# A change to a kernel

A Trainium2 kernel in Tile. Each change is traced through the code before it is run; then its result is given, and at the end why.

## The inputs

From the reference program:

~~~python
kernel_name = 'mk_xattn_seq_d2_seqx_r4_660aa7'
~~~

The reference program's inputs, by name, type and shape:

~~~text
x: float32 [16, 256, 256]
ctx_1024: float32 [16, 256, 256]
mask_BxS2_bf1: bool [16, 256]
L0_xattn_Wq: float32 [256, 256]
L0_xattn_Wk: float32 [256, 256]
L0_xattn_Wv: float32 [256, 256]
L0_xattn_Wo: float32 [256, 256]
L0_xattn_g_q: float32 [256]
L0_xattn_g_c: float32 [256]
L0_xattn_g_out: float32 [256]
L1_xattn_ln1_g: float32 [256]
L1_xattn_ln1_b: float32 [256]
L1_xattn_sa_wq: float32 [256, 256]
L1_xattn_sa_bq: float32 [256]
L1_xattn_sa_wk: float32 [256, 256]
L1_xattn_sa_bk: float32 [256]
L1_xattn_sa_wv: float32 [256, 256]
L1_xattn_sa_bv: float32 [256]
L1_xattn_sa_wo: float32 [256, 256]
L1_xattn_sa_bo: float32 [256]
L1_xattn_ln2_g: float32 [256]
L1_xattn_ln2_b: float32 [256]
L1_xattn_ca_wq: float32 [256, 256]
L1_xattn_ca_bq: float32 [256]
L1_xattn_ca_wk: float32 [256, 256]
L1_xattn_ca_bk: float32 [256]
L1_xattn_ca_wv: float32 [256, 256]
L1_xattn_ca_bv: float32 [256]
L1_xattn_ca_wo: float32 [256, 256]
L1_xattn_ca_bo: float32 [256]
L1_xattn_ln3_g: float32 [256]
L1_xattn_ln3_b: float32 [256]
L1_xattn_fc1_w: float32 [256, 1024]
L1_xattn_fc1_b: float32 [1024]
L1_xattn_fc2_w: float32 [1024, 256]
L1_xattn_fc2_b: float32 [256]
~~~

## The kernel

This version passes the check below. Parts that the changes do not touch are left out, as marked.

~~~python
from contextlib import ExitStack
import concourse.bass as bass
import concourse.tile as tile
from concourse import mybir
from concourse.masks import make_identity
from concourse._compat import with_exitstack
F32 = mybir.dt.float32
U8 = mybir.dt.uint8
I32 = mybir.dt.int32
AF = mybir.ActivationFunctionType
ALU = mybir.AluOpType
AX = mybir.AxisListType
P = 128
B, S, D = 16, 256, 256
H, HD = 16, 16
FF = 1024
NC = S // P
KC = D // P
NT = H // 4
SCALE = HD ** -0.5
EPS_RMS = 1e-6
EPS_LN = 1e-5
BIG = 2.0 ** 66
SUM_HIGH = 1e20
N_ATT = 3 * B
ORDER = [int(n) for n in "000001010102210210210121021012210101021212122222"]
Y_LIVE = 8
PT_LIVE = 6
(V_GQ, V_GC, V_G1, V_B1, V_G2, V_B2, V_G3, V_B3, V_FC1B, V_QK) = (
    0, 2, 4, 6, 8, 10, 12, 14, 16, 24,
)
NVEC = 32
(R_SAV, R_CAV, R_SAO, R_CAO, R_FC2, R_GOUT) = range(0, 6 * D, D)
NROW = 6 * D
SWAP = [(i // HD) * HD + (i + HD // 2) % HD for i in range(32)]
@with_exitstack
def xattn_kernel(
# ... lines 38 to 40 left out
    y: bass.AP,
    xt: bass.AP,
    yt: bass.AP,
    mask: bass.AP,
    w0: list,
    w0_o: bass.AP,
    sa: list,
    sa_o: bass.AP,
    ca: list,
    ca_o: bass.AP,
    fc1: bass.AP,
    fc2: bass.AP,
    vecs: bass.AP,
    rows: bass.AP,
# ... lines 55 to 57 left out
):
    nc = tc.nc
    const = ctx.enter_context(tc.tile_pool(name="const", bufs=1))
    small = ctx.enter_context(tc.tile_pool(name="small", bufs=4))
    work = tc.alloc_tile_pool(name="work", bufs=2)
    def ctile(shape, name, dtype=F32):
        return const.tile(shape, dtype, tag=name, name=name)
    ident = ctile([P, P], "ident")
    make_identity(nc, ident)
    cur = ctile([P, B * NC, D], "cur")
    def rows_of(b):
        return cur[:, NC * b : NC * b + NC, :]
    ys = {}
    xTs = {}
    yTs = {}
    def load_x(b):
        xTs[b] = work.tile([P, KC, S], F32, tag="xT", name=f"xT{b}", bufs=3)
        nc.sync.dma_start(out=xTs[b], in_=xt[b].rearrange("(k p) s -> p k s", p=P))
        nc.sync.dma_start(out=rows_of(b), in_=x[b].rearrange("(c p) d -> p c d", p=P))
    def load_y(b):
        yTs[b] = work.tile([P, KC, S], F32, tag="yT", name=f"yT{b}", bufs=Y_LIVE)
        nc.sync.dma_start(out=yTs[b], in_=yt[b].rearrange("(k p) s -> p k s", p=P))
        ys[b] = work.tile([P, NC, D], F32, tag="y", name=f"y{b}", bufs=3)
        nc.sync.dma_start(out=ys[b], in_=y[b].rearrange("(c p) d -> p c d", p=P))
    def load(b):
        load_x(b)
        load_y(b)
    def load_w(t, aps, eng):
        at = 0
        for a in aps:
            m = a.shape[1]
            eng.dma_start(out=t[:, :, at : at + m], in_=a.rearrange("(k p) n -> p k n", p=P))
            at += m
    vec = ctile([P, NVEC + 2], "vec")
    nc.scalar.dma_start(out=vec, in_=vecs)
    w0_sb = ctile([P, KC, 3 * D], "w0")
    load_w(w0_sb[:, :, : 2 * D], w0[:2], nc.scalar)
    load_x(0)
    load_y(0)
    mask_u8 = ctile([P, B * NC], "mask_u8", U8)
    w0o_sb = ctile([P, KC, D], "w0o")
    sa_sb = ctile([P, KC, 3 * D], "sa")
    sao_sb = ctile([P, KC, D], "sao")
    ca_sb = ctile([P, KC, 3 * D], "ca")
    cao_sb = ctile([P, KC, D], "cao")
    fc1_sb = ctile([P, KC, FF], "fc1")
    fc2_sb = ctile([P, FF // P, D], "fc2")
    nhalf = ctile([P, NC], "nhalf")
    nc.gpsimd.memset(nhalf, -0.5)
    turn_sb = ctile([P, 2 * S], "turn")
    cos_t, sin_t = turn_sb[:, 0:S], turn_sb[:, S : 2 * S]
    parity = [vec[:, NVEC + i : NVEC + i + 1] for i in range(2)]
    bias_sb = ctile([P, NROW], "bias")
    rope_sb = ctile([P, NC, 2, HD], "rope")
    seen = ctile([P, 2, 2 * H], "seen")
    nc.gpsimd.memset(seen, 0.0)
    dram = ctx.enter_context(tc.tile_pool(name="dram", bufs=2, space=bass.MemoryType.DRAM))
    vas = [ctile([P, NC, H, 32], f"va_{i}") for i in range(2)]
    psS = tc.alloc_tile_pool(name="psS", bufs=2, space=bass.MemoryType.PSUM)
    psA = tc.alloc_tile_pool(name="psA", bufs=1, space=bass.MemoryType.PSUM)
    psD = tc.alloc_tile_pool(name="psD", bufs=3, space=bass.MemoryType.PSUM)
    def dense_ps():
        return psD.tile([P, 512], F32, tag="d", name="d")
    mask01 = ctile([P, B * NC], "mask01")
    pads = []
    for i in range(2):
        pads.append([ctile([P, 32], f"pad{i}_{j}") for j in range(2)])
        nc.gpsimd.memset(pads[i][0], 0.0)
    zeros = work.tile([P, 512], F32, tag="inv", name="zeros")
    nc.gpsimd.memset(zeros, 0.0)
    qk_bias = ctile([P, 4, KC], "qk_bias")
    fb1 = ctile([P, FF // P], "fb1")
    def fold_bias(items):
        ps = dense_ps()
        for k in range(KC):
            for j, (t, at, vcol) in enumerate(items):
                nc.tensor.matmul(
                    ps[32 * j : 32 * j + 32, :D],
                    lhsT=vec[:, vcol + k : vcol + k + 1].to_broadcast([P, 32]),
                    rhs=t[:, k, at : at + D],
                    start=(k == 0), stop=(k == KC - 1), skip_group_check=True,
                )
        sb = work.tile([P, 2 * D], F32, tag="a", name="fold")
        nc.scalar.copy(sb[:, :D], ps[:, :D])
        hop = dram.tile([4, D], F32, tag="fold", name="fold_hop")
        nc.sync.dma_start(out=hop, in_=sb[0:P:32, :D])
        return hop
    def fold_back(hop):
        cols = small.tile([P, 4, KC], F32, tag="cols", name="cols")
        nc.sync.dma_start(
            out=cols.rearrange("p j t -> p (j t)"),
            in_=hop.rearrange("j (m p) -> p (j m)", p=P),
        )
        return cols
    qk_cols = vec[:, V_QK : V_QK + 8].rearrange("p (n t) -> p n t", t=KC)
    def fold_sa(cols):
        nc.vector.tensor_tensor(qk_bias[:, 0:2], cols[:, 0:2], qk_cols[:, 0:2], ALU.add)
    def fold_ca(cols):
        nc.vector.tensor_tensor(qk_bias[:, 2], cols[:, 0], qk_cols[:, 2], ALU.add)
        nc.vector.tensor_copy(qk_bias[:, 3], qk_cols[:, 3])
    def fold_fc1(cols):
        nc.vector.tensor_tensor(
            fb1.rearrange("p (j t) -> p j t", t=KC), cols,
            vec[:, V_FC1B : V_FC1B + FF // P].rearrange("p (j t) -> p j t", t=KC), ALU.add,
        )
    def fold_v():
        ps = dense_ps()
        for k in range(KC):
            for j in range(0, P, 32):
                nc.tensor.matmul(
                    ps[j : j + 32, :D],
                    lhsT=vec[:, V_B1 + k : V_B1 + k + 1].to_broadcast([P, 32]),
                    rhs=sa_sb[:, k, 2 * D : 3 * D],
                    start=(k == 0), stop=(k == KC - 1), skip_group_check=True,
                )
        row = bias_sb[:, R_SAV : R_SAV + D]
        nc.vector.tensor_tensor(row, ps[:, :D], row, ALU.add)
    def fold_gain(w, cols, vcol, chunks=range(KC), eng=nc.vector):
        for k in chunks:
            eng.tensor_scalar(
                w[:, k, cols], w[:, k, cols], vec[:, vcol + k : vcol + k + 1], None, ALU.mult
            )
    def inv_sqrt(src, eps, tag, r=None):
        if r is None:
            r = small.tile([P, NC], F32, tag=f"r_{tag}", name=f"r_{tag}")
        nc.gpsimd.tensor_scalar(r, src, eps, None, ALU.add)
        nc.gpsimd.tensor_tensor(r, r, nhalf, ALU.pow)
        return r
    def mean_squares(src, tag):
        ms = small.tile([P, NC], F32, tag=f"ms_{tag}", name=f"ms_{tag}")
        for c in range(NC):
            sq = work.tile([P, D], F32, tag="sq", name="sq", bufs=1)
            nc.vector.scalar_tensor_tensor(
                sq, src[:, c, :], 1.0 / D, src[:, c, :], ALU.mult, ALU.mult,
                accum_out=ms[:, c : c + 1],
            )
        return ms
    def ln_stats(src):
        st = small.tile([P, NC, 6], F32, tag="bst", name="bst")
        mv = small.tile([P, NC, 2], F32, tag="bmv", name="bmv")
        for c in range(NC):
            nc.vector.bn_stats(st[:, c, :], src[:, c, :])
            nc.vector.bn_aggr(mv[:, c, :], st[:, c, :])
        return mv, inv_sqrt(mv[:, :, 1], EPS_LN, "ln")
    def ln_apply(src, mv, r, pool):
        xn = pool.tile([P, NC, D], F32, tag="xn", name="xn")
        for c in range(NC):
            nc.vector.tensor_scalar(
                xn[:, c, :], src[:, c, :], mv[:, c, 0:1], r[:, c : c + 1],
                ALU.subtract, ALU.mult,
            )
        return xn
    def turned(src, name, pool, tag, bufs):
        ps = dense_ps()
        for c in range(NC):
            for k in range(KC):
                nc.tensor.transpose(
                    ps[:, k * S + c * P : k * S + (c + 1) * P],
                    src[:, c, k * P : (k + 1) * P], ident,
                )
        t = pool.tile([P, KC, S], F32, tag=tag, name=name, bufs=bufs)
        nc.scalar.copy(t.rearrange("p k s -> p (k s)"), ps)
        return t
    def add_bias(t, row):
        nc.gpsimd.tensor_tensor(
            t, t, bias_sb[:, row : row + D].unsqueeze(1).to_broadcast([P, NC, D]), ALU.add
        )
    def by_feature(src, w, at, ts=range(KC)):
        ps = dense_ps()
        for t in ts:
            for k in range(KC):
                for j in range(0, P, 32):
                    nc.tensor.matmul(
                        ps[j : j + 32, t * S : (t + 1) * S],
                        lhsT=w[:, k, at + t * P + j : at + t * P + j + 32], rhs=src[:, k, :],
                        start=(k == 0), stop=(k == KC - 1), skip_group_check=True,
                    )
        return ps.rearrange("p (t s) -> p t s", s=S)
    def by_token(src, w, at):
        ps = dense_ps()
        for c in range(NC):
            for k in range(KC):
                for j in range(0, P, 32):
                    nc.tensor.matmul(
                        ps[j : j + 32, c * D : (c + 1) * D],
                        lhsT=src[:, k, c * P + j : c * P + j + 32], rhs=w[:, k, at : at + D],
                        start=(k == 0), stop=(k == KC - 1), skip_group_check=True,
                    )
        return ps.rearrange("p (c d) -> p c d", d=D)
    class Att:
        def __init__(self, i):
            self.i = i
            self.layer = ORDER[i]
            self.b = ORDER[:i].count(self.layer)
            self.causal = self.layer == 1
            self.w = (w0_sb, sa_sb, ca_sb)[self.layer]
            self.w_o = (w0o_sb, sao_sb, cao_sb)[self.layer]
            self.x = rows_of(self.b)
            self.va = vas[i % 2]
            if self.causal:
                self.blocks = [[(0, 0)], [(0, 1), (1, 1)], [(1, 0)]]
                self.parts = [[(0, 0)], [(0, 1)], [(1, 1), (1, 0)]]
            else:
                self.blocks = [[(t, kc)] for t in range(KC) for kc in range(NC)]
                self.parts = self.blocks
            self.pts = {}
        def stats_x(self):
            self.pad = pads[self.b % 2]
            self.rx = self.pad[0][:, :NC]
            inv_sqrt(mean_squares(self.x, "x"), EPS_RMS, "x", self.rx)
        def stats_y(self):
            self.ry = inv_sqrt(mean_squares(ys.pop(self.b), "y"), EPS_RMS, "y")
            self.sy = small.tile([P, NC], F32, tag="sy", name="sy")
            nc.gpsimd.tensor_scalar(self.sy, self.ry, SCALE, 1.0, ALU.mult, ALU.mult)
        def stats(self):
            if self.layer == 0:
                self.stats_x()
                self.stats_y()
            else:
                self.mv, self.r = ln_stats(self.x)
        def spread(self):
            self.rq = work.tile([P, S], F32, tag="rq", name="rq")
            ps = psA.tile([P, 2, S], F32, tag="A", name="A").rearrange("p i s -> p (i s)")
            for c in range(NC):
                for j in range(0, P, 32):
                    nc.tensor.matmul(
                        ps[j : j + 32, c * P : (c + 1) * P],
                        lhsT=self.rx[:, c : c + 1].to_broadcast([P, 32]), rhs=ident,
                        start=True, stop=True, skip_group_check=True,
                    )
            nc.scalar.copy(self.rq, ps[:, :S])
        def send(self):
            if self.layer == 0 and self.i > 1:
                nc.vector.transpose(self.pad[1], self.pad[0])
                self.rq_hop = dram.tile([S], F32, tag="rq", name="rq_hop")
                for c in range(NC):
                    nc.sync.dma_start(
                        out=self.rq_hop[c * P : (c + 1) * P].rearrange("(g j) -> g j", j=32),
                        in_=self.pad[1][c:P:32],
                    )
        def receive(self):
            if self.layer == 0 and self.i > 1:
                self.rq = work.tile([P, S], F32, tag="rq", name="rq")
                nc.sync.dma_start(out=self.rq, in_=self.rq_hop.partition_broadcast(P))
        def norm(self):
            if self.layer > 0:
                self.xn = ln_apply(self.x, self.mv, self.r, work)
        def keep(self):
            if self.layer > 0:
                add_bias(self.x, R_SAO if self.layer == 1 else R_CAO)
        def turn(self):
            if self.layer == 0:
                self.hT = xTs.pop(self.b)
            else:
                self.hT = turned(self.xn, "hT", work, "hT", 2)
            self.kvT = self.hT if self.layer == 1 else yTs[self.b]
        def rotated(self, ps, n):
            bias = qk_bias[:, 2 * (self.layer - 1) + n, :]
            a = work.tile([P, KC, S], F32, tag="a", name="a")
            for t in range(KC):
# ... lines 318 to 320 left out
            u = work.tile([P, KC, S], F32, tag="u", name="u", bufs=1)
# ... lines 322 to 324 left out
            for t, table in ((a, cos_t), (u, sin_t)):
                nc.vector.tensor_tensor(
                    t, t, table.unsqueeze(1).to_broadcast([P, KC, S]), ALU.mult
                )
            return a, u
        def q(self):
            ps = by_feature(self.hT, self.w, 0)
            self.qm = work.tile([P, KC, 2, S], F32, tag="qm", name="qm", bufs=2)
            if self.layer == 0:
                rq = self.rq.unsqueeze(1).to_broadcast([P, KC, S])
                for i in range(2):
                    nc.vector.scalar_tensor_tensor(
# ... lines 337 to 339 left out
            a, u = self.rotated(ps, 0)
            nc.vector.tensor_tensor(a, a, u, ALU.add)
            for i in range(2):
                nc.vector.tensor_scalar(self.qm[:, :, i, :], a, parity[i], None, ALU.mult)
        def first_qk(self):
            self.qm = work.tile([P, KC, 2, S], F32, tag="qm", name="qm", bufs=2)
            self.kT = work.tile([P, KC, S], F32, tag="kT", name="kT", bufs=2)
# ... lines 347 to 356 left out
        def k(self):
            ps = by_feature(self.kvT, self.w, D)
            self.kT = work.tile([P, KC, S], F32, tag="kT", name="kT", bufs=2)
            if self.layer > 0:
                a, u = self.rotated(ps, 1)
                nc.vector.tensor_tensor(self.kT, a, u, ALU.add)
            else:
                nc.scalar.copy(self.kT, ps)
# ... lines 365 to 387 left out
        def scores(self, n):
# ... lines 389 to 393 left out
            pss = [psS.tile([P, 2, 512], F32, tag="S", name="S") for g in range(2)]
# ... lines 395 to 405 left out
            for ps in pss:
                pt = work.tile([P, 2, 512], F32, tag="pt", name="pt", bufs=PT_LIVE)
# ... lines 408 to 420 left out
        def values(self, n):
            for unit in self.parts[n]:
                self.value(*unit)
        def value(self, t, kc):
# ... lines 425 to 429 left out
            if first:
                self.av = psA.tile([P, 2, S], F32, tag="A", name="A")
# ... lines 432 to 439 left out
            if final and t == 0:
                self.av_sb = work.tile([P, KC, 2, S], F32, tag="av", name="av")
                self.sums = work.tile([P, 2, 2 * H], F32, tag="sums", name="sums")
                self.oT = work.tile([P, KC, S], F32, tag="oT", name="oT")
                self.hop = dram.tile([KC, 2, P, S], F32, tag="hop", name="hop")
                self.take(t, nc.scalar.copy)
        def take(self, t, copy):
            av = self.av_sb[:, t]
            copy(av, self.av)
            nc.sync.dma_start(out=self.hop[t].rearrange("i p q -> p i q"), in_=av)
        def end(self, copy=nc.vector.tensor_copy):
            self.take(1, copy)
            heads = self.hop.rearrange("t i (r e) q -> (t i r) e q", e=32)
            nc.sync.dma_start(
                out=self.sums[:, 0],
                in_=heads[:, HD, :].rearrange("g (a b) -> g a b", b=2 * H),
            )
            for t in range(KC):
                nc.sync.dma_start(out=self.oT[:, t], in_=heads[8 * t : 8 * t + 8, :HD])
        def invert(self, beside=lambda: None):
# ... lines 460 to 463 left out
            hop = dram.tile([KC, 8, S], F32, tag="inv", name="inv_hop")
# ... lines 465 to 468 left out
            self.inv = work.tile([P, KC, S], F32, tag="inv", name="inv")
# ... lines 470 to 473 left out
        def divide(self):
            nc.gpsimd.tensor_tensor(seen, seen, self.sums, ALU.add)
            nc.vector.tensor_tensor(self.oT, self.oT, self.inv, ALU.mult)
        def project(self):
            res = by_token(self.oT, self.w_o, 0)
            if self.layer == 0:
                self.s0 = work.tile([P, NC, D], F32, tag="s0", name="s0")
                nc.vector.tensor_tensor(self.s0, res, self.x, ALU.add)
                self.ro = inv_sqrt(mean_squares(self.s0, "o"), EPS_RMS, "o")
            else:
                nc.vector.tensor_tensor(self.x, res, self.x, ALU.add)
        def finish(self):
            if self.layer == 0:
                for c in range(NC):
                    nc.vector.scalar_tensor_tensor(
                        self.x[:, c, :], self.s0[:, c, :], self.ro[:, c : c + 1],
                        bias_sb[:, R_GOUT : R_GOUT + D], ALU.mult, ALU.mult,
                    )
    atts = {}
    def att(i):
        if 0 <= i < N_ATT:
            return atts.setdefault(i, Att(i))
        return None
    def do(i, *names):
        a = att(i)
        for name in names:
            if a is not None:
                getattr(a, name)()
# ... lines 502 to 505 left out
    def up_a(i, j):
        return fc1_sb[:, j, i * H1 : (i + 1) * H1]
    def down_b(j, l):
        return fc2_sb[:, 4 * j : 4 * j + 4, l * H2 : (l + 1) * H2]
    def combine():
        s1, s2, s4 = up_s
        t1, t2, t4 = down_t
        for o, a, b, op in (
            (s1, up_a(1, 0), up_a(1, 1), ALU.add),
            (s2, s1, up_a(0, 0), ALU.subtract),
            (up_a(1, 0), up_a(0, 0), up_a(1, 0), ALU.subtract),
            (s4, up_a(0, 1), s2, ALU.subtract),
            (t1, down_b(0, 1), down_b(0, 0), ALU.subtract),
            (t2, down_b(1, 1), t1, ALU.subtract),
            (down_b(0, 1), down_b(1, 1), down_b(0, 1), ALU.subtract),
            (t4, down_b(1, 0), t2, ALU.subtract),
        ):
            nc.gpsimd.tensor_tensor(o, a, b, op)
            yield
    class Mlp:
        def __init__(self, g, pool):
            self.g, self.pool = g, pool
            self.a = {}
            self.xs = [rows_of(2 * g + i) for i in range(2)]
        def stats(self):
            self.st = [ln_stats(x) for x in self.xs]
        def norm(self):
            self.xns = [ln_apply(x, *st, self.pool) for x, st in zip(self.xs, self.st)]
        def keep(self):
            for x in self.xs:
                add_bias(x, R_FC2)
        def turn(self, copy=nc.scalar.copy):
            self.hT = self.pool.tile([P, KC, 2, S], F32, tag="qm", name="hT3")
            for i, xn in enumerate(self.xns):
                ps = dense_ps()
                for c in range(NC):
                    for k in range(KC):
                        nc.tensor.transpose(
                            ps[:, k * S + c * P : k * S + (c + 1) * P],
                            xn[:, c, k * P : (k + 1) * P], ident,
                        )
                copy(self.hT[:, :, i, :], ps.rearrange("p (k s) -> p k s", s=S))
        def mix(self, tag="av"):
            b = self.hT
            if tag == "av":
                ts = self.pool.tile([P, 4, S], F32, tag=tag, name="ts")
                self.ts = [ts[:, i] for i in range(4)]
            else:
                pairs = [self.pool.tile([P, 2, S], F32, tag=tag, name="ts") for _ in range(2)]
# ... lines 555 to 561 left out
        def up_product(self, n, banks, a, b, first):
            for c in range(4):
                nc.tensor.matmul(
                    banks[c // 2][:, (c % 2) * S : (c % 2 + 1) * S],
                    lhsT=a[:, c * P : (c + 1) * P], rhs=b,
                    start=(first and c % 2 == 0), stop=True, skip_group_check=True,
                )
        def half(self, i, j, tag=None):
            if tag is not None:
                t = self.pool.tile([P, 4, S], F32, tag=tag, name=f"g{i}{j}")
                return [t[:, 0:2], t[:, 2:4]]
            if i == 0:
                return [
                    self.pool.tile([P, 2, S], F32, tag="yT", name=f"g{i}{j}", bufs=Y_LIVE)
                    for _ in range(2)
                ]
            t = self.pool.tile([P, 4, S], F32, tag="pt", name=f"g{i}{j}", bufs=PT_LIVE)
            return [t[:, 0:2], t[:, 2:4]]
        def keep_sum(self, i, j, banks):
            self.a[i, j] = self.half(i, j)
            for t, ps in zip(self.a[i, j], banks):
                nc.scalar.copy(t.rearrange("p c s -> p (c s)"), ps)
        def add_sum(self, i, j, banks):
            for t, ps in zip(self.a[i, j], banks):
                f = t.rearrange("p c s -> p (c s)")
                nc.vector.tensor_tensor(f, f, ps, ALU.add)
        def keep_or_add(self, i, j, banks):
            (self.add_sum if (i, j) in self.a else self.keep_sum)(i, j, banks)
        def gelu(self, i, j):
            banks = self.X if (i, j) == (0, 1) else None
            for c in range(4):
                t = self.a[i, j][c // 2][:, c % 2]
                src = t if banks is None else banks[c // 2][:, (c % 2) * S : (c % 2 + 1) * S]
                f = 4 * j + c
                nc.scalar.activation(t, src, AF.Gelu_apprx_tanh, bias=fb1[:, f : f + 1])
        def up(self, n):
            b, ts = self.hT, getattr(self, "ts", None)
            if n == 1:
                self.X = psS.tile([P, 2, 512], F32, tag="S", name="upX")
                self.X = [self.X[:, i] for i in range(2)]
                self.up_product(1, self.X, up_a(0, 0), b[:, 0, 0], True)
                self.keep_or_add(0, 0, self.X)
            elif n == 5:
                self.Z = psS.tile([P, 2, 512], F32, tag="S", name="upZ")
                self.Z = [self.Z[:, i] for i in range(2)]
                self.up_product(5, self.Z, up_s[0], ts[0], True)
                self.keep_sum(1, 1, self.Z)
            elif n == 6:
                self.up_product(6, self.X, up_s[1], ts[1], False)
                self.keep_sum(1, 0, self.X)
            elif n == 2:
                w = [dense_ps() for _ in range(2)]
                self.up_product(2, w, up_a(0, 1), b[:, 1, 0], True)
                self.keep_or_add(0, 0, w)
            elif n == 7:
# ... lines 617 to 624 left out
        def ups(self, *steps):
            for n in steps:
                if isinstance(n, tuple):
                    self.gelu(*n)
                else:
                    self.up(n)
        def sum_a(self, n, tags=(None, None)):
# ... lines 632 to 635 left out
            x, y, op = {
                1: (self.a[1, 0], self.a[1, 1], ALU.add),
                2: (self.s[1], self.a[0, 0], ALU.subtract),
                3: (self.a[0, 0], self.a[1, 0], ALU.subtract),
# ... lines 640 to 643 left out
        def down_product(self, ps, a, b, first):
            for c in range(NC):
                for f in range(4):
                    nc.tensor.matmul(
                        ps[:, c, :], lhsT=a[f // 2][:, f % 2, c * P : (c + 1) * P],
                        rhs=b[:, f, :], start=(first and c == 0 and f == 0), stop=True,
                        skip_group_check=True,
                    )
        def quarter(self, i, l):
            cols = slice(l * H2, (l + 1) * H2)
            return self.res[i][:, :, cols], self.xs[i][:, :, cols]
        def down(self, n):
            def bank(pool, tag):
                t = pool.tile([P, 512], F32, tag=tag, name=tag)
                return t[:, : NC * H2].rearrange("p (c d) -> p c d", d=H2)
            def begin(i, l, ps):
                res, x = self.quarter(i, l)
                nc.vector.tensor_tensor(res, ps, x, ALU.add)
            def end(i, l, ps):
                res, _ = self.quarter(i, l)
                nc.vector.tensor_tensor(res, res, ps, ALU.add)
            def store(i, l=None):
                cols = slice(0, D) if l is None else slice(l * H2, (l + 1) * H2)
                nc.sync.dma_start(
                    out=out[2 * self.g + i].rearrange("(c p) d -> p c d", p=P)[:, :, cols],
                    in_=self.res[i][:, :, cols],
                )
            last = self.g == B // 2 - 1
            if n == 1:
                self.res = [
                    self.pool.tile([P, NC, D], F32, tag="s0", name="res") for _ in range(2)
                ]
                if last:
                    self.X = psS.tile([P, 2, 512], F32, tag="S", name="downX")
                    self.X = self.X[:, 0, : NC * H2].rearrange("p (c d) -> p c d", d=H2)
                else:
                    self.X = bank(psA, "A")
                self.down_product(self.X, self.a[0, 0], down_b(0, 0), True)
                begin(0, 0, self.X)
            elif n == 5:
                self.Z = psS.tile([P, 2, 512], F32, tag="S", name="downZ")
                self.Z = self.Z[:, 0, : NC * H2].rearrange("p (c d) -> p c d", d=H2)
                self.down_product(self.Z, self.s[1], down_t[0], True)
                begin(1, 1, self.Z)
            elif n == 6:
                self.down_product(self.X, self.s[2], down_t[1], False)
                begin(0, 1, self.X)
            elif n == 2:
                w = bank(psD, "d")
                self.down_product(w, self.a[0, 1], down_b(1, 0), True)
                end(0, 0, w)
            elif n == 7:
# ... lines 696 to 703 left out
            elif n == 4:
                self.down_product(self.X, self.a[1, 1], down_t[2], False)
                begin(1, 0, self.X)
                store(1, 0 if last else None)
    rows_good = ctile([1, 1], "rows_good", I32)
    def count():
        good = small.tile([P, 1], F32, tag="good", name="good", bufs=1)
        nc.vector.tensor_scalar(seen, seen, SUM_HIGH, None, ALU.is_le)
        nc.vector.tensor_reduce(good, seen.rearrange("p a b -> p (a b)"), AX.X, ALU.min)
        ones = small.tile([P, 1], F32, tag="ones", name="ones", bufs=1)
        nc.vector.memset(ones, 1.0)
        return good, ones
    def check(good, ones):
        ps = dense_ps()
        nc.tensor.matmul(ps[:1, :1], lhsT=good, rhs=ones, start=True, stop=True)
        nc.vector.tensor_copy(rows_good, ps[:1, :1])
    mlps = [Mlp(g, work) for g in range(B // 2)]
    combined = combine()
    with tc.manual_schedule():
        idle = psS.tile([P, 2, 512], F32, tag="S", name="idle")[:, 0]
        for n in (512, 256):
            nc.tensor.matmul(idle[:, :n], lhsT=ident, rhs=zeros[:, :n], start=True, stop=True)
        fold_gain(w0_sb, slice(0, D), V_GQ)
        gate = dram.tile([1, 1], F32, tag="gate", name="gate", bufs=1)
        nc.sync.dma_start(out=gate, in_=w0_sb[0:1, KC - 1, 0:1])
        load_w(w0_sb[:, :, 2 * D :], w0[2:], nc.sync)
        nc.sync.dma_start(out=mask_u8, in_=mask)
        load(1)
        load_w(w0o_sb, [w0_o], nc.sync)
        load(2)
        do(0, "stats_x")
        fold_gain(w0_sb, slice(D, 2 * D), V_GC)
        do(0, "turn", "first_qk")
        fold_gain(w0_sb, slice(2 * D, 3 * D), V_GC)
        nc.vector.tensor_copy(mask01, mask_u8)
        for va in vas:
            nc.gpsimd.memset(va[:, :, :, HD:], 1.0)
        do(1, "stats", "turn")
        load(3)
        load_w(sa_sb, sa, nc.sync)
        kept = {}
        for j in range(N_ATT):
            slot = next(i for i in range(max(j - 1, 0), N_ATT + 1) if (ORDER + [0])[i] != 1)
            kept.setdefault(slot, []).append(j)
        pieces = [(ca_sb[:, :, j * D : (j + 1) * D], [ca[j]], nc.sync) for j in range(3)]
        pieces.append((cao_sb, [ca_o], nc.sync))
        for j in range(4):
            cols = slice(j * D, (j + 1) * D)
            pieces.append((fc1_sb[:, :, cols], [fc1[:, cols]], nc.sync))
        for j in range(4):
            pieces.append((fc2_sb[:, 2 * j : 2 * j + 2], [fc2[j * D : (j + 1) * D]], nc.sync))
        for i in range(N_ATT):
            a, last = att(i), att(i - 1)
            ahead = att(i + 3)
            if i > 1 and ahead is not None and ahead.layer == 0:
                load(ahead.b)
            finishing = i >= 3 and att(i - 3).layer == 0
            follows = (
                finishing and i + 2 < N_ATT
                and att(i + 2).layer == 1 and att(i + 2).b == att(i - 3).b
            )
            for n in range(len(a.blocks)):
                if n == 0 and a.causal and not finishing:
                    do(i + 2, "stats")
                a.scores(n)
                if n > 0:
                    a.values(n - 1)
                elif last is not None:
                    last.values(-1)
                final = len(a.blocks) - 1
                if n == 0:
                    if i == 0:
                        a.v()
                        do(1, "spread")
                    late = finishing and i + 2 < N_ATT and att(i + 2).layer == 0
                    if not follows and not late and (finishing or not a.causal):
                        do(i + 2, "stats")
                    do(i - 1, "end")
                    if late:
                        do(i + 2, "stats")
                    do(i - 3, "finish")
                    if follows:
                        do(i + 2, "stats")
                    if not finishing:
                        do(i + 2, "norm")
                    if i == N_ATT - 3:
                        mlps[0].stats()
                    if i == N_ATT - 2:
                        mlps[0].norm()
                    do(i - 2, "divide")
                    if i == N_ATT - 1:
                        mlps[0].turn(nc.vector.tensor_copy)
                        mlps[0].keep()
                    do(i + 1, "q")
                elif n == 1:
                    if a.causal:
                        do(i + 1, "k")
                    if last is not None:
                        last.invert(lambda: do(i + 2, "send"))
                    else:
                        do(i + 2, "send")
                    do(i + 2, "receive")
                    if not a.causal:
                        do(i + 1, "k")
                    if finishing:
                        do(i + 2, "norm")
                    for j in kept.get(i, ()):
                        att(j).keep()
                    if i == N_ATT - 1:
                        do(i - 2, "project")
                        mlps[1].norm()
                if n == final - 1:
                    do(i + 1, "v")
                    if i == N_ATT - 2:
                        mlps[1].stats()
                    if i == N_ATT - 1:
                        mlps[0].up(2)
                        mlps[0].mix("hT")
                if n == final:
                    if i == N_ATT - 1:
                        mlps[1].turn(nc.vector.tensor_copy)
                    else:
                        do(i - 2, "project")
                    do(i + 2, "turn")
                if i == 0 and n == 0:
                    load(4)
                    nc.sync.dma_start(out=bias_sb, in_=rows.partition_broadcast(P))
                    nc.sync.dma_start(out=turn_sb, in_=turn)
                if i == 0 and n == 3:
                    fold_v()
                if i == 1 and n == 0:
                    load_w(sao_sb, [sa_o], nc.sync)
                if i == 1 and n == 2:
                    nc.sync.dma_start(
                        out=rope_sb, in_=rope.rearrange("(c p) t d -> p c t d", p=P)
                    )
                if i == 1 and n == 3:
                    sa_hop = fold_bias([(sa_sb, 0, V_B1), (sa_sb, D, V_B1)] * 2)
                if i == 2 and n == 2:
                    sa_cols = fold_back(sa_hop)
                if i == 2 and n == 3:
                    fold_gain(sa_sb, slice(0, 3 * D), V_G1)
                if i == 3 and n == 3:
                    fold_sa(sa_cols)
                if i > 3 and n in (1, 2) and ahead is not None and ahead.layer > 0:
                    for piece in pieces[:1]:
                        load_w(*piece)
                    del pieces[:1]
                if i == 6 and n == 3:
                    ca_hop = fold_bias([(ca_sb, 0, V_B2)] * 4)
                if i == 8 and n == 2:
                    ca_cols = fold_back(ca_hop)
                    fold_gain(ca_sb, slice(0, D), V_G2)
                    fold_ca(ca_cols)
                if i == 11 and n == 3:
                    fc1_hop = fold_bias([(fc1_sb, j * D, V_B3) for j in range(4)])
                if i == 14 and n == 2:
                    fold_fc1(fold_back(fc1_hop))
                if i in (14, 15) and n == 1:
                    fold_gain(fc1_sb, slice(0, FF), V_G3, [i - 14], nc.gpsimd)
                if n == 1 and i > 15 and not a.causal:
                    next(combined, None)
        last = att(N_ATT - 1)
        last.values(-1)
        last.end(nc.scalar.copy)
        mlps[0].up(1)
        do(N_ATT - 2, "divide")
        mlps[0].ups(5, 6, (0, 0))
        do(N_ATT - 2, "project")
        mlps[1].mix()
# ... lines 874 to 876 left out
        for g in range(B // 2):
            this = mlps[g]
            ahead, next_but_one = (mlps[i] if i < B // 2 else None for i in (g + 1, g + 2))
            if g == 0:
                ahead.ups(2, 1)
            elif ahead is not None:
                ahead.up(1)
            if g == 0:
                last.divide()
            if ahead is not None:
                this.sum_a(1)
            if next_but_one is not None:
                next_but_one.stats()
            if ahead is not None:
                ahead.ups(5, 6)
                this.sum_a(2)
            if g == 0:
                ahead.gelu(0, 0)
                last.project()
            elif ahead is not None:
                ahead.ups(2, (0, 0))
            if ahead is not None:
                ahead.ups(7, (1, 1), 3, (1, 0), 4, (0, 1))
                this.sum_a(3)
            this.down(1)
            final = g == B // 2 - 2
            if next_but_one is not None:
                next_but_one.norm()
                next_but_one.keep()
            if final:
                ahead.sum_a(1, ("qm", "av"))
            this.down(5)
            if final:
                ahead.sum_a(2)
            this.down(6)
            this.sum_a(4)
            this.down(2)
            if next_but_one is not None:
                next_but_one.turn()
                next_but_one.mix()
            if final:
                ahead.sum_a(3)
            this.down(7)
            this.down(3)
# ... lines 921 to 925 left out
    tc.no_sync_barrier()
    work.release()
    psD.release()
    psA.release()
    psS.release()
    n_good = nc.values_load(rows_good[0:1, 0:1])
    with tc.If(n_good < P):
        with tc.tile_pool(name="gen", bufs=1) as gen, tc.tile_pool(
            name="gps", bufs=2, space=bass.MemoryType.PSUM
        ) as gps:
            hop = dram.tile([8 * P], F32, tag="qk_row", name="qk_hop", bufs=1)
            nc.sync.dma_start(
                out=hop.rearrange("(n p) -> p n", p=P),
                in_=qk_bias.rearrange("p n t -> p (n t)"),
            )
            qk_row = gen.tile([P, 4, D], F32, tag="qk_row", name="qk_row")
            nc.sync.dma_start(
                out=qk_row.rearrange("p n d -> p (n d)"), in_=hop.partition_broadcast(P)
            )
            shifted_layers(
                tc, gen, gps, small, x, y, cur, ident, mask01, nhalf, bias_sb, qk_row, rope_sb,
                w0_sb, w0o_sb, sa_sb, sao_sb, ca_sb, cao_sb,
            )
        with tc.tile_pool(name="late2", bufs=2) as late2, tc.tile_pool(
# ... lines 950 to 967 left out
def shifted_layers(
    tc, pool, psum, small, x, y, cur, ident, mask01, nhalf, bias_sb, qk_row, rope_sb,
    w0_sb, w0o_sb, sa_sb, sao_sb, ca_sb, cao_sb,
):
    nc = tc.nc
    def big_ps():
        return psum.tile([P, 2, 512], F32, tag="big", name="gbig", bufs=3)
    def bank_ps():
        return psum.tile([P, 512], F32, tag="bank", name="gbank", bufs=2)
    def wtile(shape, tag, bufs=1):
        return pool.tile(shape, F32, tag=tag, name=f"g_{tag}", bufs=bufs)
# ... lines 979 to 984 left out
    maskb = wtile([P, B * NC], "maskb")
    nc.vector.tensor_scalar(maskb, mask01, -1.0, BIG, ALU.add, ALU.mult)
    pad0 = wtile([P, NC, 2 * H, 32], "pad0")
    nc.vector.memset(pad0, 0.0)
# ... lines 989 to 999 left out
    def inv_sqrt(src, eps, tag):
        r = small.tile([P, NC], F32, tag=f"r_{tag}", name=f"r_{tag}")
        nc.gpsimd.tensor_scalar(r, src, eps, None, ALU.add)
        nc.gpsimd.tensor_tensor(r, r, nhalf, ALU.pow)
        return r
    def rms(src, tag):
        ms = small.tile([P, NC], F32, tag=f"ms_{tag}", name=f"ms_{tag}")
        for c in range(NC):
            sq = wtile([P, D], "sq")
            nc.vector.scalar_tensor_tensor(
                sq, src[:, c, :], 1.0 / D, src[:, c, :], ALU.mult, ALU.mult,
                accum_out=ms[:, c : c + 1],
            )
        return inv_sqrt(ms, EPS_RMS, tag)
    def layernorm(src):
        st = small.tile([P, NC, 6], F32, tag="bst", name="bst")
        mv = small.tile([P, NC, 2], F32, tag="bmv", name="bmv")
# ... lines 1017 to 1027 left out
    def turned(src, tag):
        ps = bank_ps()
        for c in range(NC):
            for k in range(KC):
                nc.tensor.transpose(
                    ps[:, k * S + c * P : k * S + (c + 1) * P],
                    src[:, c, k * P : (k + 1) * P], ident,
                )
        t = wtile([P, KC, S], tag)
        nc.scalar.copy(t.rearrange("p k s -> p (k s)"), ps)
        return t
    def project(qT, kT, w):
        qk = big_ps()
        v = bank_ps()
        for c in range(NC):
            tok = slice(c * P, (c + 1) * P)
            for o, src, cols in (
                (qk[:, c, :D], qT, slice(0, D)),
                (qk[:, c, D:], kT, slice(D, 2 * D)),
# ... lines 1047 to 1056 left out
        for cols, bias in ((slice(0, D), bias_q), (slice(D, 2 * D), bias_k)):
# ... lines 1058 to 1070 left out
    def attend(pad, v, causal, w_o):
# ... lines 1072 to 1164 left out
        ps = big_ps()
# ... lines 1166 to 1172 left out
        den = small.tile([P, NC, H], F32, tag="den", name="den")
# ... lines 1174 to 1193 left out
        xt = wtile([P, NC, D], "x")
        nc.sync.dma_start(out=xt, in_=x[b].rearrange("(c p) d -> p c d", p=P))
        yt = wtile([P, NC, D], "y")
# ... lines 1197 to 1222 left out
        at = cur[:, NC * b : NC * b + NC, :]
# ... lines 1224 to 1228 left out
        for n, (w, row_v, row_o, w_o) in enumerate(
            ((sa_sb, R_SAV, R_SAO, sao_sb), (ca_sb, R_CAV, R_CAO, cao_sb))
        ):
# ... lines 1232 to 1247 left out
def kernel(**inputs):
# ... lines 1249 to 1294 left out
    ap = {
        k[3:]: nc.dram_tensor(k, a.shape, mybir.dt.from_np(a.dtype), kind="ExternalInput").ap()
        for k, a in arrays.items()
    }
    out = nc.dram_tensor("out", (B, S, D), F32, kind="ExternalOutput").ap()
# ... lines 1300 to 1310 left out
~~~

## The check

Each version is built for the chip and then run in the instruction-level simulator with its race detector on. The run must end, and the outputs must be finite and agree with the reference within bounds. A version can fail by a data race, a semaphore race, a deadlock, NaN or inf, wrong values, a read of memory that it has not written, or a refusal by the build. The simulator fills memory that was never written with NaN and refuses most reads of bytes that still belong to an earlier tile. Tile gives a tile its slot at its first write; tiles of one tag take their slots in the order in which the code first writes them, while other ready work may be reordered; a deadlock over slots is found when the kernel is built. The race detector takes semaphore waits and drains, with what follows from them, as order. Queue order serves between TensorE's matmuls and transposes, except in the row-tile case below; on another engine it does not order a compute instruction's write after an earlier compute instruction's read, whatever the distance. It also counts as data races, when nothing orders them, two engines on one PSUM bank and 32-partition quadrant, reads included; two matmuls from different row tiles of one tiling mode into one bank and quadrant; and two Pool instructions in which different Q7 cores both read or both write the same 16 partitions, the cores being counted from each operand's start partition. A wait on an engine's compute instruction covers its earlier compute instructions. Most reads of SBUF or PSUM bytes last written under another tensor's name are refused, padding included.

## Change 1, to the kernel above

~~~diff
--- before.py
+++ after.py
@@ -70,18 +70,20 @@
     ys = {}
     xTs = {}
     yTs = {}
-    def load_x(b):
+    def batch(b):
         xTs[b] = work.tile([P, KC, S], F32, tag="xT", name=f"xT{b}", bufs=3)
-        nc.sync.dma_start(out=xTs[b], in_=xt[b].rearrange("(k p) s -> p k s", p=P))
-        nc.sync.dma_start(out=rows_of(b), in_=x[b].rearrange("(c p) d -> p c d", p=P))
-    def load_y(b):
         yTs[b] = work.tile([P, KC, S], F32, tag="yT", name=f"yT{b}", bufs=Y_LIVE)
-        nc.sync.dma_start(out=yTs[b], in_=yt[b].rearrange("(k p) s -> p k s", p=P))
         ys[b] = work.tile([P, NC, D], F32, tag="y", name=f"y{b}", bufs=3)
-        nc.sync.dma_start(out=ys[b], in_=y[b].rearrange("(c p) d -> p c d", p=P))
-    def load(b):
-        load_x(b)
-        load_y(b)
+        return [
+            (rows_of(b), x[b].rearrange("(c p) d -> p c d", p=P)),
+            (ys[b], y[b].rearrange("(c p) d -> p c d", p=P)),
+            (xTs[b], xt[b].rearrange("(k p) s -> p k s", p=P)),
+            (yTs[b], yt[b].rearrange("(k p) s -> p k s", p=P)),
+        ]
+    def load(b, order=(0, 1, 2, 3)):
+        pieces = batch(b)
+        for n in order:
+            nc.sync.dma_start(out=pieces[n][0], in_=pieces[n][1])
     def load_w(t, aps, eng):
         at = 0
         for a in aps:
@@ -92,8 +94,7 @@
     nc.scalar.dma_start(out=vec, in_=vecs)
     w0_sb = ctile([P, KC, 3 * D], "w0")
     load_w(w0_sb[:, :, : 2 * D], w0[:2], nc.scalar)
-    load_x(0)
-    load_y(0)
+    load(0, (2, 0, 3, 1))
     mask_u8 = ctile([P, B * NC], "mask_u8", U8)
     w0o_sb = ctile([P, KC, D], "w0o")
     sa_sb = ctile([P, KC, 3 * D], "sa")
@@ -150,28 +151,17 @@
         )
         return cols
     qk_cols = vec[:, V_QK : V_QK + 8].rearrange("p (n t) -> p n t", t=KC)
-    def fold_sa(cols):
-        nc.vector.tensor_tensor(qk_bias[:, 0:2], cols[:, 0:2], qk_cols[:, 0:2], ALU.add)
-    def fold_ca(cols):
-        nc.vector.tensor_tensor(qk_bias[:, 2], cols[:, 0], qk_cols[:, 2], ALU.add)
+    def fold_att(cols, row_v):
+        for n, j in ((0, 0), (1, 1), (2, 3)):
+            nc.vector.tensor_tensor(qk_bias[:, n], cols[:, j], qk_cols[:, n], ALU.add)
         nc.vector.tensor_copy(qk_bias[:, 3], qk_cols[:, 3])
+        row = bias_sb[:, R_SAV : R_SAV + D]
+        nc.vector.tensor_tensor(row, row_v, row, ALU.add)
     def fold_fc1(cols):
         nc.vector.tensor_tensor(
             fb1.rearrange("p (j t) -> p j t", t=KC), cols,
             vec[:, V_FC1B : V_FC1B + FF // P].rearrange("p (j t) -> p j t", t=KC), ALU.add,
         )
-    def fold_v():
-        ps = dense_ps()
-        for k in range(KC):
-            for j in range(0, P, 32):
-                nc.tensor.matmul(
-                    ps[j : j + 32, :D],
-                    lhsT=vec[:, V_B1 + k : V_B1 + k + 1].to_broadcast([P, 32]),
-                    rhs=sa_sb[:, k, 2 * D : 3 * D],
-                    start=(k == 0), stop=(k == KC - 1), skip_group_check=True,
-                )
-        row = bias_sb[:, R_SAV : R_SAV + D]
-        nc.vector.tensor_tensor(row, ps[:, :D], row, ALU.add)
     def fold_gain(w, cols, vcol, chunks=range(KC), eng=nc.vector):
         for k in chunks:
             eng.tensor_scalar(
@@ -721,7 +711,7 @@
     combined = combine()
     with tc.manual_schedule():
         idle = psS.tile([P, 2, 512], F32, tag="S", name="idle")[:, 0]
-        for n in (512, 256):
+        for n in (512, 384):
             nc.tensor.matmul(idle[:, :n], lhsT=ident, rhs=zeros[:, :n], start=True, stop=True)
         fold_gain(w0_sb, slice(0, D), V_GQ)
         gate = dram.tile([1, 1], F32, tag="gate", name="gate", bufs=1)
@@ -745,18 +735,23 @@
         for j in range(N_ATT):
             slot = next(i for i in range(max(j - 1, 0), N_ATT + 1) if (ORDER + [0])[i] != 1)
             kept.setdefault(slot, []).append(j)
-        pieces = [(ca_sb[:, :, j * D : (j + 1) * D], [ca[j]], nc.sync) for j in range(3)]
-        pieces.append((cao_sb, [ca_o], nc.sync))
+        due = [(ca_sb[:, :, j * D : (j + 1) * D], ca[j]) for j in (1, 2)] + [(cao_sb, ca_o)]
         for j in range(4):
             cols = slice(j * D, (j + 1) * D)
-            pieces.append((fc1_sb[:, :, cols], [fc1[:, cols]], nc.sync))
+            due.append((fc1_sb[:, :, cols], fc1[:, cols]))
         for j in range(4):
-            pieces.append((fc2_sb[:, 2 * j : 2 * j + 2], [fc2[j * D : (j + 1) * D]], nc.sync))
+            due.append((fc2_sb[:, 2 * j : 2 * j + 2], fc2[j * D : (j + 1) * D]))
+        due = [(t, w.rearrange("(k p) n -> p k n", p=P)) for t, w in due]
+        def load_next(i):
+            n = 2 if i > 1 and ahead is not None and ahead.layer == 0 else int(i > 2)
+            for t, w in due[:n]:
+                nc.sync.dma_start(out=t, in_=w)
+            del due[:n]
         for i in range(N_ATT):
             a, last = att(i), att(i - 1)
             ahead = att(i + 3)
             if i > 1 and ahead is not None and ahead.layer == 0:
-                load(ahead.b)
+                due[:0] = batch(ahead.b)
             finishing = i >= 3 and att(i - 3).layer == 0
             follows = (
                 finishing and i + 2 < N_ATT
@@ -779,6 +774,7 @@
                     if not follows and not late and (finishing or not a.causal):
                         do(i + 2, "stats")
                     do(i - 1, "end")
+                    load_next(i)
                     if late:
                         do(i + 2, "stats")
                     do(i - 3, "finish")
@@ -803,6 +799,7 @@
                     else:
                         do(i + 2, "send")
                     do(i + 2, "receive")
+                    load_next(i)
                     if not a.causal:
                         do(i + 1, "k")
                     if finishing:
@@ -829,8 +826,8 @@
                     load(4)
                     nc.sync.dma_start(out=bias_sb, in_=rows.partition_broadcast(P))
                     nc.sync.dma_start(out=turn_sb, in_=turn)
-                if i == 0 and n == 3:
-                    fold_v()
+                if i == 0 and n == 1:
+                    load_w(ca_sb, ca[:1], nc.sync)
                 if i == 1 and n == 0:
                     load_w(sao_sb, [sa_o], nc.sync)
                 if i == 1 and n == 2:
@@ -838,27 +835,25 @@
                         out=rope_sb, in_=rope.rearrange("(c p) t d -> p c t d", p=P)
                     )
                 if i == 1 and n == 3:
-                    sa_hop = fold_bias([(sa_sb, 0, V_B1), (sa_sb, D, V_B1)] * 2)
+                    att_hop = fold_bias(
+                        [(sa_sb, j * D, V_B1) for j in range(3)] + [(ca_sb, 0, V_B2)]
+                    )
                 if i == 2 and n == 2:
-                    sa_cols = fold_back(sa_hop)
+                    att_cols = fold_back(att_hop)
+                    row_v = work.tile([P, D], F32, tag="sq", name="row_v", bufs=1)
+                    nc.sync.dma_start(out=row_v, in_=att_hop[2].partition_broadcast(P))
                 if i == 2 and n == 3:
                     fold_gain(sa_sb, slice(0, 3 * D), V_G1)
                 if i == 3 and n == 3:
-                    fold_sa(sa_cols)
-                if i > 3 and n in (1, 2) and ahead is not None and ahead.layer > 0:
-                    for piece in pieces[:1]:
-                        load_w(*piece)
-                    del pieces[:1]
-                if i == 6 and n == 3:
-                    ca_hop = fold_bias([(ca_sb, 0, V_B2)] * 4)
+                    fold_att(att_cols, row_v)
                 if i == 8 and n == 2:
-                    ca_cols = fold_back(ca_hop)
                     fold_gain(ca_sb, slice(0, D), V_G2)
-                    fold_ca(ca_cols)
                 if i == 11 and n == 3:
                     fc1_hop = fold_bias([(fc1_sb, j * D, V_B3) for j in range(4)])
+                if i == 12 and n == 1:
+                    fc1_cols = fold_back(fc1_hop)
                 if i == 14 and n == 2:
-                    fold_fc1(fold_back(fc1_hop))
+                    fold_fc1(fc1_cols)
                 if i in (14, 15) and n == 1:
                     fold_gain(fc1_sb, slice(0, FF), V_G3, [i - 14], nc.gpsimd)
                 if n == 1 and i > 15 and not a.causal:
~~~

### Trace

1. Hunks in order.
 - `load_x`/`load_y` become `batch(b)`, which makes tiles xT, yT, y and returns four (destination, source) pairs. `load` issues them in a given order.
 - `load(0, (2, 0, 3, 1))` replaces `load_x(0)`, `load_y(0)`.
 - `fold_sa`, `fold_ca` and `fold_v` go. `fold_att(cols, row_v)` writes qk_bias[:, 0..3] and the R_SAV row of bias_sb.
 - The idle matmul width goes from 256 to 384 on one psS tile.
 - `pieces` becomes `due`, drained by `load_next(i)`. Batches are put at its front by `due[:0] = batch(ahead.b)`.
 - `load_next(i)` is called at n == 0 after `end` and at n == 1 after `receive`.
 - ca[:1] is loaded at i == 0, n == 1.
 - `fold_bias` at i == 1, n == 3 takes three sa slices and one ca slice.
 - At i == 2, n == 2 a new tile `row_v`, tag "sq", bufs=1, is written by DMA. It is read at i == 3, n == 3.
 - `fold_back(fc1_hop)` moves from i == 14 to i == 12, n == 1.

2. First load. The indices (2, 0, 3, 1) give xT0, rows 0, yT0, y0, which is the earlier order. Default loads put rows and y first; all four are still issued on nc.sync. Tiles get slots at the first write, so making a tile in `batch` early takes no slot. Closes.

3. Idle. `zeros` is [P, 512] and filled by `nc.gpsimd.memset(zeros, 0.0)`. A 384-column output fits the 512-column bank that `[:, 0]` names. Closes.

4. Does `load_next` deliver batches in time? At i = 2 ahead is att 5, ORDER[5] = 1, so n = int(2 > 2) = 0. At i = 3 ahead is att 6, layer 0, batch 5: two pieces at n = 0 (rows, y) and two at n = 1 (xT, yT). Att 6 first takes stats at i = 4, and its `turn` comes at the last block of i = 4, so all four loads are issued before. Every attention has at least three blocks, so both calls always occur and a batch never stays behind. `ahead` is a variable of the enclosing function, assigned before each call. Closes.

5. Do the weights arrive before use? i = 4 (ahead 7, layer 1) takes ca 1 and ca 2; i = 6 takes cao and fc1 piece 0; i = 8 takes fc1 pieces 1 and 2; i = 9 takes fc1 piece 3 and fc2 piece 0; i = 10 takes two more fc2 pieces; i = 11 has ahead 14, layer 0, so batch pieces; i = 12 takes the last. The first layer-2 attention is 11, whose k and v run at i = 10, after i = 4. `fc1_hop` reads fc1_sb at i = 11, n = 3, after i = 9. The slices rearrange with "(k p) n -> p k n": a D-row slice of fc2 gives k = 2, matching `fc2_sb[:, 2 * j : 2 * j + 2]`. Closes.

6. Are the folded biases right? `fold_bias` items are j = 0, 1, 2 at sa columns 0, D, 2D with V_B1, and j = 3 at ca column 0 with V_B2. Hop row j holds item j. `((0, 0), (1, 1), (2, 3))` takes sa q, sa k, ca q. Row 2 is sa v, and `att_hop[2].partition_broadcast(P)` gives it to `row_v`. The sa gain is applied at i = 2, n = 3, after the i = 1 matmuls; ca column 0 is loaded at i = 0, n = 1 and gained only at i = 8. Each item writes its own 32 partitions of the bank, so one item's start flag clears only its own quadrant; the Trainium skill's PSUM page gives that zero region as bank by quadrant. Values close.

7. Who reads qk_bias and R_SAV first? Att 5, the first of layer 1, does q and k at i = 4, after fold_att at i = 3, n = 3. bias_sb is loaded at i = 0. Closes. The fc1 fold: `fold_back` at i = 12 follows the hop at i = 11, and cols use small with bufs=4; three uses of the tag have become two. Closes.

8. The tile `row_v = work.tile([P, D], F32, tag="sq", name="row_v", bufs=1)`. The tag is also that of `sq = work.tile([P, D], F32, tag="sq", name="sq", bufs=1)` in mean_squares, with the same pool and a single slot. Is any sq written between the DMA at i == 2, n == 2 and fold_att's read at i == 3, n == 3?
 - Before it, i = 2, n = 0: stats of att 4 (layer 0) write sq. Those readers and writers are earlier, so the DMA obtains the slot.
 - i = 2, n = 3: att 2 is layer 0, so `blocks` has KC * NC = 4 entries and final = 3. `if n == final:` runs `do(i - 2, "project")`, i.e. project of att 0.
 - Att 0 has layer 0, so project reaches `self.ro = inv_sqrt(mean_squares(self.s0, "o"), EPS_RMS, "o")`, which writes two sq tiles on nc.vector.
 - i = 3, n = 3: project of att 1 (layer 0) writes two more, again in the code before `fold_att(att_cols, row_v)`.

9. Consequence. The first sq of project(0) is, by code order of the tag, the tile after row_v. It needs row_v's slot, free only after row_v's last accessor: `nc.vector.tensor_tensor(row, row_v, row, ALU.add)` in fold_att. That read is itself on nc.vector and later in the code. The Vector queue is strict FIFO, so in code order the sq write waits on an instruction behind it.

10. Could reordering save it? fold_att depends on att_cols, row_v, vec and bias_sb, not on project(0), so a free scheduler could lift it ahead of the sq write. But the whole stretch stands under `with tc.manual_schedule():`, whose name and the hand-placed interleaving indicate that code order is kept. The printed slot uses agree: xT4, loaded at i = 0, n = 0, needs xT1's slot (bufs=3), and `do(i + 1, "q")`, its reader, is written before `load(4)`. How the builder treats a blocked tile there is not printed; that is the remaining doubt.

11. Would it otherwise be a race or a stale read? Tile orders the slot by release, so no overlap of sq and row_v is admitted; the cycle is what remains.

12. Forecast. Loads, weight order and folded values close. The one fault found is the single "sq" slot held by row_v across project(0) and project(1), with its releasing read behind them on the same engine. In code order this is met on every run, and a deadlock over slots would be reported when the kernel is built.

Verdict before the run: it deadlocks (chance of passing: 8 in 100).

### Result

The version deadlocked.

~~~text
DeadlockException: Deadlock detected!
Tile sq_843 (needed by I-844, InstTensorScalarPtr from kernel.py::180) is waiting for a slot of tag 'sq' (without tag= or offset=, a tile's tag is its name) of pool 'work' (bufs=1); all of that tag's slots are held by row_v_802.
Tile A_923 (needed by I-924, InstMatmult from kernel.py::424) is waiting for a slot of tag 'A' (without tag= or offset=, a tile's tag is its name) of pool 'psA' (bufs=1); all of that tag's slots are held by A_814.
If the tiles on a line above must be live at the same time, raise bufs= for their tag or give some of them another tag.
  line 1295, in kernel: with tile.TileContext(nc) as tc:
~~~

## Trying a fix

Steps 8 to 10 found this. sq_843, written by I-844, is project(0)'s scratch waiting for row_v_802, whose release, fold_att, stands behind it on Vector. A_923 behind A_814 is likely a consequence. The row's write and read must both fit between project(0) and project(1).

~~~diff
--- before.py
+++ after.py
@@ -841,9 +841,9 @@
                 if i == 2 and n == 2:
                     att_cols = fold_back(att_hop)
+                if i == 2 and n == 3:
                     row_v = work.tile([P, D], F32, tag="sq", name="row_v", bufs=1)
                     nc.sync.dma_start(out=row_v, in_=att_hop[2].partition_broadcast(P))
-                if i == 2 and n == 3:
                     fold_gain(sa_sb, slice(0, 3 * D), V_G1)
-                if i == 3 and n == 3:
+                if i == 3 and n == 2:
                     fold_att(att_cols, row_v)
                 if i == 8 and n == 2:
~~~

At i = 2, n = 3 the DMA now follows project(0); the read at i = 3, n = 2 precedes project(1). The stats between them are those of att 5, layer 1, which use ln_stats and no sq. Every wait then points backwards, and no SBUF is added. Att 5 still reads the biases later. The risk is a left-out sq user or a second fault that the deadlock hid; both look small. Chance of passing: 88 in 100.

The patched version passed the check.

The run confirms that the patch cures the fault; the patched version was not run on a chip. The sentence in the try that says the write and the read "must both fit between project(0) and project(1)" is too strong: a tag of its own would serve, for 1 KiB per partition. The patch shortens the row's life in the code at both ends: the DMA is written after `project` of attention 0, and its reader a block earlier. That no left-out line writes `sq` in between was a guess, and no build refused it.

## Why change 1 failed

The deciding rule is in the message: a tile waits while all slots of its tag are held. The single slot and the order of the writes come from the code. The passing kernel also has the bufs=1 `sq`, but in its printed lines only `mean_squares` uses that tag of pool `work`, and each tile dies with its own instruction, so nothing could hold the slot across a block.

On a chip. The build stops while the instructions are being ordered, so no program exists and nothing reaches a chip.

The trace in hindsight. Steps 8 and 9 decided it, and both hold. The recount agrees: `due` starts with 3 + 4 + 4 = 11 weight pieces, taken as 2 at each of i = 4, 6, 8, 9 and 10 and 1 at i = 12; NC = 2 gives two `sq` tiles per `project`; attention 5 is the first of layer 1.

Step 10 read the meaning of `manual_schedule` from its name; its doubt about a blocked tile there is settled by the message: the build stops. The line about tag 'A' was not foreseen. It went with a patch that touches only `row_v` and `fold_att`, which bears out that it was a consequence. The other closed places are consistent with the pass of the patched version.

To carry over. When a new tile borrows the tag of a single-slot scratch buffer and lives across steps of a hand-ordered schedule, list every write of that tag between its first write and its last read. Any such write placed ahead of the releasing read on one engine's queue closes a cycle. A write on another engine does so too if the releasing read waits, directly or through other engines, for that write or for something queued behind it.
